# A change to a kernel

A Trainium2 kernel in Tile. Each change is traced through the code before it is run; then its result is given, and at the end why.

## The inputs

From the reference program:

~~~python
kernel_name = 'mk_cond_resid_d4_seqx_r4_c98ce7'
~~~

The reference program's inputs, by name, type and shape:

~~~text
x: float32 [32, 64, 1024]
itok_B_0_15: int32 [32]
itok_B_0_2: int32 [32]
itok_B_0_7: int32 [32]
L0_cond_weights: float32 [16, 64, 64]
L1_cond_W: float32 [1024, 1024]
L1_cond_lora_A: float32 [16, 1024, 16]
L1_cond_lora_B: float32 [16, 16, 1024]
L2_cond_W: float32 [1024, 1024]
L2_cond_lora_A: float32 [5, 1024, 32]
L2_cond_lora_B_w: float32 [1024, 32]
L3_cond_W: float32 [1024, 1024]
L3_cond_Wr: float32 [8, 1024]
L3_cond_A: float32 [8, 16, 1024]
L3_cond_B: float32 [8, 1024, 16]
~~~

## The kernel

This version passes the check below.

~~~python
from contextlib import ExitStack, nullcontext
import concourse.bass as bass
import concourse.tile as tile
from concourse import mybir
from concourse._compat import with_exitstack
from concourse.masks import make_identity
F32 = mybir.dt.float32
F16 = mybir.dt.float16
I32 = mybir.dt.int32
U32 = mybir.dt.uint32
AF = mybir.ActivationFunctionType
ALU = mybir.AluOpType
PSUM = bass.MemoryType.PSUM
P = 128
D = 1024
KC = D // P
NB = 4
HB = 512
HALVES = 2
E, R3 = 8, 16
R1, R2 = 16, 32
HC = E * R3 + E
SX = 16.0
SW = 256.0
POOL_LOW = True
STEPS = ("P1", "P2", "P6", "P7", "P4", "P5", "P3")
@with_exitstack
def kernel_body(ctx: ExitStack, tc, x, idx, cst, w0, wts, a1, b1, a2, b2, a3, b3, out):
    nc = tc.nc
    pool = lambda name, bufs, **kw: ctx.enter_context(tc.tile_pool(name=name, bufs=bufs, **kw))
    const = pool("const", 1)
    raw = pool("raw", 1)
    state = pool("state", 7)
    wring = pool("wring", 2)
    tring = pool("tring", 6)
    stage = pool("stage", 4)
    part = pool("part", 3)
    gat = pool("gath", 1)
    small = pool("small", 2)
    psum = pool("psum", 8, space=PSUM)
    def bank(shape, dtype, name):
        return psum.tile(shape, dtype, tag="b", name=name)
    def block(name):
        return state.tile([P, 4, HB], F32, tag="x", name=name)
    ident = const.tile([P, P], F16, name="ident")
    make_identity(nc, ident)
    idx_sb = const.tile([P, 128], I32, name="idx_sb")
    nc.sync.dma_start(idx_sb, idx)
    cst_sb = const.tile([P, 208], F32, name="cst_sb")
    nc.sync.dma_start(cst_sb, cst)
    eye64 = cst_sb[:, 0:64]
    own1 = const.tile([P, P], F16, name="own1")
    nc.vector.tensor_copy(own1, cst_sb[:, 64:192])
    own1 = own1.rearrange("p (j n) -> p j n", j=1).to_broadcast([P, NB, P])
    own2 = cst_sb[:, 192:194]
    iota8 = cst_sb[:, 200:208]
    offs = const.tile([P, 96], I32, name="offs")
    for lo, hi, rows, col in ((0, 16, 64, 112), (48, 64, 16, 113)):
        nc.vector.tensor_scalar(offs[:, lo:hi], idx_sb[:, lo:hi], rows, None, ALU.mult)
        nc.vector.tensor_tensor(
            offs[:, lo:hi], offs[:, lo:hi], idx_sb[:, col : col + 1].to_broadcast([P, hi - lo]), ALU.add)
    bias = const.tile([P, 16, E], F32, name="bias")
    last_split = [None]
    def hold(dma, until):
        if until is not None:
            how = mybir.DependencyInfo(mybir.DependencyClass.Sync, mybir.DependencyReason.DATA)
            tc.add_manual_dep(dma.ins, until.ins.name, how, reason="loads in the order of need")
        return dma
    def split(src, hi, lo, scale):
        first = nc.scalar.activation(hi, src, AF.Copy, scale=scale)
        nc.vector.scalar_tensor_tensor(lo, src, scale, hi, ALU.mult, ALU.subtract)
        last_split[0] = first
        return first
    def gather(dst, src, col):
        return nc.gpsimd.indirect_dma_start(
            out=dst, out_offset=None, in_=src,
            in_offset=bass.IndirectOffsetOnAxis(ap=offs[:, col : col + 1], axis=0),
        )
    raws = {}
    PIECES = [slice(0, 2 * HB), slice(2 * HB, 4 * HB)]
    def load_raw(ph, name, after=None):
        lam = ph % 3
        i, j = int(name[1]) - 1, int(name[2]) - 1
        t = raw.tile([P, 4 * HB], F32, tag=name, name=f"{name}_{ph}")
        hold(nc.sync.dma_start(t, wts[lam, i * 2 + j]), after)
        if lam == 2 and i == j:
            for k in range(4):
                d = t[:, k * (HB + P) : k * (HB + P) + P]
                nc.gpsimd.tensor_tensor(d, d, ident, ALU.add)
        raws[name] = t
    def sums(ph):
        A11, A12, A21, A22 = (raws[n] for n in ("A11", "A12", "A21", "A22"))
        res = []
        for n, p in enumerate(PIECES):
            nc.gpsimd.tensor_tensor(A11[:, p], A11[:, p], A21[:, p], ALU.subtract)
            s = part.tile([P, 2 * HB], F32, tag="tp", name=f"s2_{ph}_{n}")
            nc.gpsimd.tensor_tensor(s, A22[:, p], A11[:, p], ALU.subtract)
            nc.gpsimd.tensor_tensor(A12[:, p], A12[:, p], s, ALU.subtract)
            res.append(s)
        return res
    def prep_w(g):
        if g >= 6 * len(STEPS):
            return
        ph, st = g // len(STEPS), STEPS[g % len(STEPS)]
        blk = wring.tile([P, 2, 4 * HB], F16, tag="w", name=f"w_{ph}_{st}")
        if st == "P6":
            src = sums(ph)
        else:
            t = raws[{"P1": "A11", "P2": "A12", "P7": "A11", "P4": "A22", "P5": "A21", "P3": "A12"}[st]]
            src = [t[:, p] for p in PIECES]
        for n, p in enumerate(PIECES):
            if st == "P5":
                nc.gpsimd.tensor_tensor(src[n], src[n], raws["A22"][:, p], ALU.add)
            split(src[n], blk[:, 0, p], blk[:, 1, p], -SW if st == "P4" else SW)
        wblk[g] = blk
        if ph < 5:
            for name in {"P7": ("A11",), "P5": ("A22", "A21"), "P3": ("A12",)}.get(st, ()):
                load_raw(ph + 1, name)
    wblk = {}
    X = [[None, None], [None, None]]
    def hl_tile(name):
        return tring.tile([P, 2, 4, HB], F16, tag="t", name=name)
    def split_block(src, name, pool_low=False):
        t = hl_tile(name)
        for p in range(2):
            k = slice(2 * p, 2 * p + 2)
            if pool_low:
                nc.scalar.copy(t[:, 0, k, :], src[:, k, :])
                nc.gpsimd.tensor_tensor(t[:, 1, k, :], src[:, k, :], t[:, 0, k, :], ALU.subtract)
            else:
                split(src[:, k, :], t[:, 0, k, :], t[:, 1, k, :], 1.0)
        return t
    def load_w0(H, q, after=None):
        s = H * 2 + q
        b = gat.tile([P, 2, NB, P], F16, tag="w0", name=f"w0_{s}", bufs=2)
        nc.gpsimd.memset(b, 0.0)
        for j in range(NB):
            g = gat.tile([P, 64], F32, tag="g0", name=f"g0_{s}_{j}", bufs=NB)
            hold(gather(g, w0, s * NB + j), after)
            nc.vector.scalar_tensor_tensor(g, g, SW, eye64, ALU.mult, ALU.add)
            for h in range(2):
                r = slice(h * 64, h * 64 + 64)
                nc.vector.tensor_copy(b[r, 0, j, r], g[r])
                nc.vector.tensor_tensor(b[r, 1, j, r], g[r], b[r, 0, j, r], ALU.subtract)
        return b
    def load_x(H, q, j, after=None):
        t = stage.tile([P, D], F32, tag="st", name=f"x_{H}_{q}_{j}")
        hold(nc.sync.dma_start(t, x[H * 8 + q * 4 + j]), after)
        return t
    def l0_loads(H, q, n=NB, after=None):
        return load_w0(H, q, after), {j: load_x(H, q, j) for j in range(n)}
    def l0(H, q, loaded, halves, first=False):
        w, xs = loaded
        for i in range(2):
            X[i][q] = block(f"x{i}{q}_{H}")
        goal, kept = [X[0][q], X[1][q]], []
        def step(j):
            xx = part.tile([P, 2, D], F16, tag="tp", name=f"xx_{H}_{q}_{j}")
            at = split(xs[j], xx[:, 0], xx[:, 1], SX)
            if first and j < 2:
                xs[j + 2] = load_x(H, q, j + 2, after=at)
            if first and j == 1:
                load_raw(0, "A11", after=at)
            if first and j == 2:
                load_raw(0, "A12", after=at)
            no = slice(j * P, (j + 1) * P)
            for i in range(2):
                ps = bank([P, 4, P], F32, f"l0_{H}_{q}_{j}_{i}")
                for k in range(4):
                    kk = slice((i * 4 + k) * P, (i * 4 + k + 1) * P)
                    nc.tensor.matmul(ps[:, k, :], xx[:, 0, kk], w[:, 0, j, :], start=True, stop=False)
                    nc.tensor.matmul(ps[:, k, :], xx[:, 0, kk], w[:, 1, j, :], start=False, stop=False)
                    nc.tensor.matmul(ps[:, k, :], xx[:, 1, kk], w[:, 0, j, :], start=False, stop=True)
                if halves is not None:
                    split(ps, halves[i][:, 0, :, no], halves[i][:, 1, :, no], 1.0 / SW)
                kept.append((i, no, ps))
            if not first or j == NB - 1:
                for i, no, ps in kept:
                    nc.scalar.activation(goal[i][:, :, no], ps, AF.Copy, scale=1.0 / SW)
                kept.clear()
        return [lambda j=j: step(j) for j in range(NB)]
    chosen = []
    def load_a(H, q, src, rank, col, lab, after=None):
        n = KC * rank
        t = tring.tile([P, 2 * NB * KC, 2 * R2], F16, tag="t", name=f"{lab}_{H}_{q}")
        per = D // n
        for b0 in range(0, 2 * NB, per):
            g = stage.tile([P, D], F32, tag="st", name=f"{lab}f_{H}_{q}_{b0}")
            for b in range(per):
                c = col + (H * 2 + q) * 2 * NB + b0 + b
                with tc.issue_after(chosen[-8].ins) if len(chosen) >= 8 else nullcontext():
                    v = nc.sync.value_load(idx_sb[0:1, c : c + 1], min_val=0, max_val=src.shape[0] - 1)
                    chosen.append(nc.sync.dma_start(
                        g[:, b * n : (b + 1) * n], src[bass.ds(v, 1)].rearrange("b p c -> p (b c)")))
                hold(chosen[-1], after)
            gv = g.rearrange("p (c r) -> p c r", r=rank)
            c = slice(b0 * KC, (b0 + per) * KC)
            split(gv, t[:, c, 0:rank], t[:, c, rank : 2 * rank], SW)
        return t.rearrange("p (b k) r -> p b k r", k=KC)
    def load_b1(H, q, after=None):
        all_ = tring.tile([P, NB, D], F16, tag="t", name=f"b1_{H}_{q}")
        for j in range(NB):
            g = stage.tile([P, D], F32, tag="st", name=f"b1f_{H}_{q}_{j}")
            hold(gather(g, b1, 48 + (H * 2 + q) * NB + j), after)
            t = all_[:, j, :]
            nc.scalar.activation(t, g, AF.Copy, scale=SW)
            nc.vector.scalar_tensor_tensor(t[64:128], g[64:128], SW, t[64:128], ALU.mult, ALU.subtract)
        return all_
    def stack(lab, m):
        st = small.tile([P, NB, P], F16, tag="stk", name=f"stk{lab}", bufs=1)
        v = st.rearrange("p j (a h r) -> p j a h r", a=2, h=2)
        mb = m.rearrange("p j (a r) -> p j a r", a=1).to_broadcast([P, NB, 2, 32])
        nc.vector.tensor_copy(v[:, :, :, 0, :], mb)
        nc.vector.tensor_tensor(v[:, :, :, 1, :], mb, v[:, :, :, 0, :], ALU.subtract)
        return st
    def turn(lab, st, own=None):
        pt = bank([P, NB, P], F16, f"tr{lab}")
        for j in range(NB):
            nc.tensor.transpose(pt[:, j, :], st[:, j, :], ident)
        t = small.tile([P, NB, P], F16, tag="stT", name=f"stT{lab}")
        if own is None:
            nc.vector.tensor_copy(t, pt)
        else:
            nc.vector.tensor_tensor(t, pt, own, ALU.mult)
        return t
    def operand(k, ts):
        return ts[k // 4], k % 4
    def down1_low(H, q, ts, a):
        lab = f"a{H}{q}"
        ps = bank([P, NB, 64], F32, f"dn{lab}")
        for j in range(NB):
            n = slice(j * P, (j + 1) * P)
            o = ps[:, j, :].rearrange("p (b r) -> p b r", b=2)
            for k in range(KC):
                t, kc = operand(k, ts)
                ab = a[:, 2 * j : 2 * j + 2, k, 0 : 2 * R1]
                last = k == KC - 1
                both = lambda **f: nc.tensor.matmul(o, t[:, 0, kc, n], ab, **f)
                one = lambda **f: nc.tensor.matmul(o[:, :, 0:R1], t[:, 1, kc, n], ab[:, :, 0:R1], **f)
                if k == 0:
                    both(start=True, stop=False)
                    one(start=False, stop=False)
                else:
                    one(start=False, stop=False)
                    both(start=False, stop=last)
        pv = ps.rearrange("p j (b h r) -> p (j b) h r", b=2, h=2)
        u = small.tile([P, NB, 32], F32, tag="u", name=f"u{lab}", bufs=1)
        uv = u.rearrange("p j (b r) -> p (j b) r", b=2)
        nc.scalar.activation(uv, pv[:, :, 1, :], AF.Copy, scale=1.0 / SW)
        m = small.tile([P, NB, 32], F32, tag="m", name=f"m{lab}", bufs=1)
        mv = m.rearrange("p j (b r) -> p (j b) r", b=2)
        nc.vector.scalar_tensor_tensor(mv, pv[:, :, 0, :], 1.0 / SW, uv, ALU.mult, ALU.add)
        return stack(lab, m)
    def down2_low(H, q, ts, a):
        lab = f"b{H}{q}"
        ps = bank([P, NB, 64], F32, f"dn{lab}")
        for j in range(NB):
            n = slice(j * P, (j + 1) * P)
            o = ps[:, j, :].rearrange("p (b r) -> p b r", b=2)
            for k in range(KC):
                t, kc = operand(k, ts)
                ah = a[:, 2 * j : 2 * j + 2, k, 0:R2]
                al = a[:, 2 * j : 2 * j + 2, k, R2 : 2 * R2]
                nc.tensor.matmul(o, t[:, 0, kc, n], ah, start=(k == 0), stop=False)
                nc.tensor.matmul(o, t[:, 0, kc, n], al, start=False, stop=False)
                nc.tensor.matmul(o, t[:, 1, kc, n], ah, start=False, stop=(k == KC - 1))
        u = small.tile([P, NB, 32], F32, tag="u", name=f"u{lab}", bufs=1)
        nc.vector.tensor_scalar(u, ps[:, :, 32:64], own2[:, 1:2], None, ALU.mult)
        m = small.tile([P, NB, 32], F32, tag="m", name=f"m{lab}", bufs=1)
        nc.vector.scalar_tensor_tensor(m, ps[:, :, 0:32], own2[:, 0:1], u, ALU.mult, ALU.add)
        return stack(lab, m)
    def router(H, q, j, ts):
        blk = (H * 2 + q) * NB + j
        n = slice(j * P, (j + 1) * P)
        ps = bank([P, HC], F32, f"r_{blk}")
        for k in range(KC):
            t, kc = operand(k, ts)
            nc.tensor.matmul(ps, t[:, 0, kc, n], a3s[:, 0, k, :], start=(k == 0), stop=False)
            nc.tensor.matmul(ps, t[:, 0, kc, n], a3s[:, 1, k, :], start=False, stop=False)
            nc.tensor.matmul(ps, t[:, 1, kc, n], a3s[:, 0, k, :], start=False, stop=(k == KC - 1))
        lg = small.tile([P, E], F32, tag="lg", name=f"lg_{blk}")
        nc.vector.scalar_tensor_tensor(lg, ps[:, P:HC], 1.0 / (SX * SW), bias[:, blk, :], ALU.mult, ALU.add)
        mx = small.tile([P, 8], F32, tag="mx", name=f"mx_{blk}")
        nc.vector.max(out=mx, in_=lg)
        mi = small.tile([P, 8], U32, tag="mi", name=f"mi_{blk}")
        nc.vector.max_index(out=mi, in_max=mx, in_values=lg)
        mf = small.tile([P, 2], F32, tag="mf", name=f"mf_{blk}")
        nc.vector.tensor_copy(mf, mi[:, 0:2])
        ex = small.tile([P, 2], F32, tag="ex", name=f"ex_{blk}")
        nc.vector.tensor_scalar(ex, mx[:, 0:2], mx[:, 0:1], None, ALU.subtract)
        nc.scalar.activation(ex, ex, AF.Exp)
        sm = small.tile([P, 1], F32, tag="sm1", name=f"sm_{blk}")
        nc.vector.tensor_tensor(sm, ex[:, 0:1], ex[:, 1:2], ALU.add)
        nc.vector.reciprocal(sm, sm)
        wt = small.tile([P, 2], F32, tag="wt", name=f"wt_{blk}")
        nc.vector.tensor_scalar(wt, ex, sm, 2.0 / SW, ALU.mult, ALU.mult)
        g1 = small.tile([P, E], F32, tag="g1", name=f"g1_{blk}")
        nc.vector.tensor_scalar(g1, iota8, mf[:, 0:1], wt[:, 0:1], ALU.is_equal, ALU.mult)
        g2 = small.tile([P, E], F32, tag="g2", name=f"g2_{blk}")
        nc.vector.tensor_scalar(g2, iota8, mf[:, 1:2], wt[:, 1:2], ALU.is_equal, ALU.mult)
        nc.vector.tensor_tensor(g1, g1, g2, ALU.add)
        hg = small.tile([P, E, R3], F32, tag="hg", name=f"hg_{blk}")
        nc.vector.tensor_tensor(
            hg, ps[:, 0:P].rearrange("p (e r) -> p e r", e=E),
            g1.rearrange("p (e r) -> p e r", r=1).to_broadcast([P, E, R3]), ALU.mult)
        st = small.tile([P, 2, P], F16, tag="st3", name=f"st3_{blk}", bufs=4)
        hgf = hg.rearrange("p e r -> p (e r)")
        nc.vector.tensor_copy(st[:, 0, :], hgf)
        nc.vector.tensor_tensor(st[:, 1, :], hgf, st[:, 0, :], ALU.subtract)
        return st
    def router_turn(H, q, sts):
        res = []
        for j, st in enumerate(sts):
            blk = (H * 2 + q) * NB + j
            pt = bank([P, 2, P], F16, f"tr3_{blk}")
            for h in range(2):
                nc.tensor.transpose(pt[:, h, :], st[:, h, :], ident)
            t = small.tile([P, 2, P], F16, tag="gT", name=f"gT_{blk}", bufs=4)
            nc.vector.tensor_copy(t, pt)
            res.append(t)
        return res
    def phase(ph, b_ops, avec0, bvec0, at):
        H, lam = ph // 3, ph % 3
        s = 1.0 / SW if lam < 2 else 1.0 / (SX * SW)
        g0 = ph * len(STEPS)
        B11, B21 = b_ops
        ops = {"P1": B11, "P2": B21}
        low, ups, avec, bvec = {}, {}, {0: avec0, 1: None}, {0: bvec0}
        def lora_down(q, ts):
            if lam == 2:
                low[q] = []
                return [lambda j=j: low[q].append(router(H, q, j, ts)) for j in range(NB)]
            return [lambda: low.update({q: (down1_low, down2_low)[lam](H, q, ts, avec[q])})]
        def lora_turn(q):
            ups[q] = router_turn(H, q, low[q]) if lam == 2 else turn(f"{lam}{H}{q}", low[q], own1 if lam == 0 else None)
        def lora_up(ps, i, q, u, last=False):
            f = dict(start=False, stop=last, skip_group_check=True)
            c = slice(i * HB + u * P, i * HB + (u + 1) * P)
            if lam == 0:
                for j in range(NB):
                    nc.tensor.matmul(ps[:, j * P : (j + 1) * P], bvec[q][:, j, c], ups[q][:, j, :], **f)
            elif lam == 1:
                nc.tensor.matmul(ps, b2st[:, c], ups[q].rearrange("p j n -> p (j n)"), **f)
            else:
                c = slice(i * HB, (i + 1) * HB)
                t = ups[q][u]
                f["stop"] = False
                nc.tensor.matmul(ps, t[:, 0, :], b3s[:, 0, c], **f)
                nc.tensor.matmul(ps, t[:, 0, :], b3s[:, 1, c], **f)
                f["stop"] = last
                nc.tensor.matmul(ps, t[:, 1, :], b3s[:, 0, c], **f)
        def unit(ps, step, u, start, lora=None):
            w = wblk[g0 + STEPS.index(step)].rearrange("p h (k o) -> p h k o", k=4)
            t = ops[step]
            c = slice(u * P, (u + 1) * P)
            todo = [(a, b, k) for k in range(4) for a, b in ((0, 0), (0, 1), (1, 0))]
            def product(n):
                a, b, k = todo[n]
                f = dict(start=start and n == 0, stop=n == len(todo) - 1, skip_group_check=not start)
                if lam < 2:
                    nc.tensor.matmul(ps, w[:, a, k, c], t[:, b, k, :], **f)
                else:
                    nc.tensor.matmul(ps, t[:, a, k, c], w[:, b, k, :], **f)
            def close():
                lora_up(ps, *lora, u)
                product(len(todo) - 1)
            for n in range(len(todo) - (lora is not None)):
                product(n)
            return close
        def mm(step, u):
            return bank([P, HB], F32, f"{step}_{ph}_{u}")
        def done(t, i, q, u):
            if lam == 2:
                blk = (H * 2 + q) * NB + u
                nc.sync.dma_start(out[blk, :, i * HB : (i + 1) * HB], t[:, u, :])
        stt = nc.vector.scalar_tensor_tensor
        x11, x12, x21, x22 = X[0][0], X[0][1], X[1][0], X[1][1]
        def add(t, u, ps, base=None):
            base = t if base is None else base
            stt(t[:, u, :], ps, s, base[:, u, :], ALU.mult, ALU.add)
        def copy(t, u, ps):
            nc.scalar.activation(t[:, u, :], ps, AF.Copy, scale=s)
        def copied(name, ps, u, kept={}):
            if u % 2 == 0:
                kept[name] = part.tile([P, 2, HB], F32, tag="tp", name=f"{name}_{ph}_{u}")
            copy(kept[name], u % 2, ps)
            return kept[name][:, u % 2, :]
        prep_w(g0 + 1)
        pa = [mm("P1", u) for u in range(4)]
        c11 = block(f"c11_{ph}")
        todo = at("P1") + lora_down(0, (B11, B21))
        for u in range(4):
            unit(pa[u], "P1", u, True)
            if lam < 2:
                add(c11, u, pa[u], x11)
            else:
                copy(c11, u, pa[u])
            if len(todo) > 3 - u:
                todo.pop(0)()
        while todo:
            todo.pop(0)()
        x12, x22 = X[0][1], X[1][1]
        T1 = block(f"t1_{ph}")
        T4 = block(f"t4_{ph}")
        ops["P6"] = hl_tile(f"T2_{ph}")
        for p in range(2):
            k = slice(2 * p, 2 * p + 2)
            nc.vector.tensor_tensor(T1[:, k, :], x12[:, k, :], x11[:, k, :], ALU.subtract)
            T2 = part.tile([P, 2, HB], F32, tag="tp", name=f"T2f_{ph}_{p}")
            nc.vector.tensor_tensor(T2, x22[:, k, :], T1[:, k, :], ALU.subtract)
            split(T2, ops["P6"][:, 0, k, :], ops["P6"][:, 1, k, :], 1.0)
            nc.gpsimd.tensor_tensor(T4[:, k, :], T2, x21[:, k, :], ALU.subtract)
        prep_w(g0 + 2)
        at("P2")
        pb, close = [None] * 4, [None] * 4
        def closed(u):
            close[u]()
            add(c11, u, pb[u])
            done(c11, 0, 0, u)
        for u in range(4):
            pb[u] = mm("P2", u)
            close[u] = unit(pb[u], "P2", u, True, lora=(0, 0))
            if u == 1:
                lora_turn(0)
            if u > 1:
                closed(u - 2)
        closed(2)
        closed(3)
        ops["P7"] = hl_tile(f"T3_{ph}")
        for p in range(2):
            k = slice(2 * p, 2 * p + 2)
            T3 = part.tile([P, 2, HB], F32, tag="tp", name=f"T3f_{ph}_{p}")
            nc.gpsimd.tensor_tensor(T3, x22[:, k, :], x12[:, k, :], ALU.subtract)
            split(T3, ops["P7"][:, 0, k, :], ops["P7"][:, 1, k, :], 1.0)
        prep_w(g0 + 3)
        B12 = split_block(x12, f"B12_{ph}", POOL_LOW)
        ops["P3"] = B22 = split_block(x22, f"B22_{ph}")
        if avec[1] is None and lam < 2:
            avec[1] = fetch_a(ph, 1)
        c12, c21, c22 = (x12, x21, x22) if lam < 2 else (block(f"c{n}_{ph}") for n in ("12", "21", "22"))
        for u in range(4):
            unit(pa[u], "P6", u, False)
            if lam < 2:
                nc.gpsimd.tensor_tensor(c12[:, u, :], c12[:, u, :], copied("u2", pa[u], u), ALU.add)
            else:
                copy(c12, u, pa[u])
        prep_w(g0 + 4)
        todo = lora_down(1, (B12, B22))
        for u in range(4):
            unit(pa[u], "P7", u, False)
            if lam < 2:
                nc.gpsimd.tensor_tensor(c21[:, u, :], c21[:, u, :], copied("u3", pa[u], u), ALU.add)
            else:
                copy(c21, u, pa[u])
            if todo:
                todo.pop(0)()
        ops["P4"] = split_block(T4, f"T4_{ph}")
        X[0][0], X[1][0], X[0][1], X[1][1] = c11, c21, c12, c22
        prep_w(g0 + 5)
        todo = at("P4")
        ops["P5"] = split_block(T1, f"T1_{ph}")
        if lam == 0:
            bvec[1] = load_b1(H, 1)
        for u in range(4):
            pd = mm("P4", u)
            close = unit(pd, "P4", u, True, lora=(1, 0))
            if u == 0:
                lora_turn(1)
            close()
            add(c21, u, pd)
            done(c21, 1, 0, u)
            lora_up(pa[u], 1, 1, u, last=True)
            if lam < 2:
                add(c22, u, pa[u])
            else:
                copy(c22, u, pa[u])
            if todo:
                todo.pop(0)()
        prep_w(g0 + 6)
        todo = at("P5")
        pe = [mm("P5", u) for u in range(4)]
        for u in range(4):
            unit(pe[u], "P5", u, True)
            add(c22, u, pe[u])
            done(c22, 1, 1, u)
            if todo:
                todo.pop(0)()
        prep_w(g0 + 7)
        for u in range(4):
            unit(pe[u], "P3", u, False, lora=(0, 1))()
            add(c12, u, pe[u])
            done(c12, 0, 1, u)
    def fetch_a(ph, q, after=None):
        if ph % 3 == 0:
            return load_a(ph // 3, q, a1, R1, 16, "a1", after)
        if ph % 3 == 1:
            return load_a(ph // 3, q, a2, R2, 64, "a2", after)
    def first_ops(H):
        return hl_tile(f"B11_{H * 3}"), hl_tile(f"B21_{H * 3}")
    nxt = {"ops": first_ops(0)}
    for step in l0(0, 0, l0_loads(0, 0, 2), nxt["ops"], first=True):
        step()
    at = last_split[0]
    prep_w(0)
    second = l0_loads(0, 1)
    nxt["a"] = fetch_a(0, 0, at)
    load_raw(0, "A21", at)
    load_raw(0, "A22", at)
    nxt["b"] = load_b1(0, 0, at)
    b2st = const.tile([P, D], F16, name="b2st")
    b3s = const.tile([P, 2, D], F16, name="b3s")
    a3s = const.tile([P, 2, KC, HC], F16, name="a3s")
    def load_lora_b2():
        g = stage.tile([P, D], F32, tag="st", name="b2f")
        nc.sync.dma_start(g, b2)
        nc.scalar.activation(b2st, g, AF.Copy, scale=SW)
        nc.vector.scalar_tensor_tensor(b2st[64:128], g[64:128], SW, b2st[64:128], ALU.mult, ALU.subtract)
    def load_last_lora():
        g = stage.tile([P, D], F32, tag="st", name="b3f")
        nc.scalar.dma_start(g, b3)
        split(g, b3s[:, 0, :], b3s[:, 1, :], SW)
        for h in range(2):
            g = stage.tile([P, KC // 2 * HC], F32, tag="st", name=f"a3f_{h}")
            kk = slice(h * KC // 2, (h + 1) * KC // 2)
            nc.scalar.dma_start(g, a3[:, kk, :].rearrange("p k c -> p (k c)"))
            gv = g.rearrange("p (k c) -> p k c", c=HC)
            split(gv, a3s[:, 0, kk, :], a3s[:, 1, kk, :], SW)
        lang = const.tile([P, 16], F32, name="lang")
        nc.vector.tensor_copy(lang, idx_sb[:, 96:112])
        for j in range(16):
            nc.vector.tensor_scalar(bias[:, j, :], iota8, lang[:, j : j + 1], 5.0, ALU.is_equal, ALU.mult)
    for ph in range(6):
        def at(where):
            if where == "P1" and ph == 0:
                return l0(0, 1, second, None)
            if where == "P2" and ph == 1:
                load_last_lora()
            if where == "P2" and ph == 2:
                nxt["x"] = l0_loads(1, 0, after=last_split[0])
            if where == "P4" and ph == 0:
                load_lora_b2()
            if where == "P4" and ph == 2:
                nxt["ops"] = first_ops(1)
                steps = l0(1, 0, nxt["x"], nxt["ops"])
                nxt["a"] = fetch_a(3, 0)
                return steps
            if where == "P5" and ph < 5:
                if ph % 3 < 2:
                    nxt["ops"] = split_block(X[0][0], f"B11_{ph + 1}"), split_block(X[1][0], f"B21_{ph + 1}")
                    nxt["a"], nxt["b"] = fetch_a(ph + 1, 0), None
                else:
                    steps = l0(1, 1, l0_loads(1, 1, after=last_split[0]), None)
                    nxt["b"] = load_b1(1, 0)
                    return steps
            return []
        phase(ph, nxt["ops"], nxt["a"], nxt["b"], at)
def _constants():
    import numpy as np
    p = np.arange(128)
    c = np.zeros((128, 208), np.float32)
    c[p, p % 64] = SW
    half = p // 64
    c[:, 64:192] = ((p // 16 % 2)[:, None] == half[None, :])
    c[:, 192] = (half == 0) * 0.5 / SW
    c[:, 193] = (half == 1) * 0.5 / SW
    c[:, 200:208] = np.arange(8)
    return c
def kernel(x, itok_B_0_15, itok_B_0_2, itok_B_0_7, L0_cond_weights, L1_cond_W, L1_cond_lora_A, L1_cond_lora_B,
           L2_cond_W, L2_cond_lora_A, L2_cond_lora_B_w, L3_cond_W, L3_cond_Wr, L3_cond_A, L3_cond_B):
    import numpy as np
    import concourse.bacc as bacc
    from concourse.bass_utils import run_bass_kernel_spmd
    i15, i2, i7 = (np.asarray(a).astype(np.int32) for a in (itok_B_0_15, itok_B_0_2, itok_B_0_7))
    pair = lambda i: np.repeat(i.reshape(16, 2).T, 64, axis=0)
    every = lambda i: np.broadcast_to(i[None, :], (128, 32))
    quad = lambda i: np.tile(np.repeat(i.reshape(16, 2).T, 16, axis=0), (4, 1))
    p = np.arange(128, dtype=np.int32)[:, None]
    pad = np.concatenate([p % 64, p % 16] * 8, axis=1)
    idx = np.concatenate([pair(i15), every(i15), quad(i15), every(i2), pair(i7), pad], axis=1)
    f = lambda a: np.asarray(a)
    blocks = lambda w: w.reshape(2, 4, 128, 2, 512).transpose(3, 0, 2, 1, 4).reshape(4, 128, 2048)
    down = lambda a, n, r: a.reshape(n, 8, 128, r).transpose(0, 2, 1, 3).reshape(n * 128, 8 * r)
    a3 = np.concatenate([f(L3_cond_A).reshape(128, 1024), f(L3_cond_Wr)], axis=0)
    arrays = {
        "x": f(x).reshape(16, 128, 1024),
        "idx": idx,
        "cst": _constants(),
        "w0": f(L0_cond_weights).reshape(16 * 64, 64),
        "wts": np.stack([blocks(f(L1_cond_W)), blocks(f(L2_cond_W).T), blocks(f(L3_cond_W).T)]),
        "a1": down(f(L1_cond_lora_A), 16, 16).reshape(16, 128, 128),
        "b1": f(L1_cond_lora_B).reshape(256, 1024),
        "a2": down(f(L2_cond_lora_A), 5, 32).reshape(5, 128, 256),
        "b2": np.tile(f(L2_cond_lora_B_w).T, (4, 1)),
        "a3": a3.T.reshape(8, 128, 136).transpose(1, 0, 2),
        "b3": f(L3_cond_B).transpose(0, 2, 1).reshape(128, 1024),
    }
    arrays = {f"in_{k}": np.ascontiguousarray(v) for k, v in arrays.items()}
    nc = bacc.Bacc("TRN2", target_bir_lowering=False, num_devices=1)
    args = [nc.dram_tensor(k, v.shape, mybir.dt.from_np(v.dtype), kind="ExternalInput").ap() for k, v in arrays.items()]
    out = nc.dram_tensor("out_0", (16, 128, 1024), F32, kind="ExternalOutput").ap()
    with tile.TileContext(nc, schedule_with_timeline_sim=True) as tc:
        kernel_body(tc, *args, out)
    r = run_bass_kernel_spmd(nc, [arrays], core_ids=[0])
    return np.asarray(r.results[0]["out_0"]).reshape(32, 64, 1024)
~~~

## The check

Each version is built for the chip and then run in the instruction-level simulator with its race detector on. The run must end, and the outputs must be finite and agree with the reference within bounds. A version can fail by a data race, a semaphore race, a deadlock, NaN or inf, wrong values, a read of memory that it has not written, or a refusal by the build. The simulator fills memory that was never written with NaN and refuses most reads of bytes that still belong to an earlier tile. Tile gives a tile its slot at its first write; tiles of one tag take their slots in the order in which the code first writes them, while other ready work may be reordered; a deadlock over slots is found when the kernel is built. The race detector takes semaphore waits and drains, with what follows from them, as order. Queue order serves between TensorE's matmuls and transposes, except in the row-tile case below; on another engine it does not order a compute instruction's write after an earlier compute instruction's read, whatever the distance. It also counts as data races, when nothing orders them, two engines on one PSUM bank and 32-partition quadrant, reads included; two matmuls from different row tiles of one tiling mode into one bank and quadrant; and two Pool instructions in which different Q7 cores both read or both write the same 16 partitions, the cores being counted from each operand's start partition. A wait on an engine's compute instruction covers its earlier compute instructions. Most reads of SBUF or PSUM bytes last written under another tensor's name are refused, padding included.

## Change 1, to the kernel above

~~~diff
--- before.py
+++ after.py
@@ -149,36 +149,55 @@
         return t
     def l0_loads(H, q, n=NB, after=None):
         return load_w0(H, q, after), {j: load_x(H, q, j) for j in range(n)}
-    def l0(H, q, loaded, halves, first=False):
+    def l0(H, q, loaded, halves):
         w, xs = loaded
         for i in range(2):
             X[i][q] = block(f"x{i}{q}_{H}")
-        goal, kept = [X[0][q], X[1][q]], []
+        goal, xx, ps = [X[0][q], X[1][q]], {}, {}
+        def split_x(j):
+            xx[j] = part.tile([P, 2, D], F16, tag="tp", name=f"xx_{H}_{q}_{j}")
+            return split(xs[j], xx[j][:, 0], xx[j][:, 1], SX)
+        def product(j, i):
+            p = ps[j, i] = bank([P, 4, P], F32, f"l0_{H}_{q}_{j}_{i}")
+            for k in range(4):
+                kk = slice((i * 4 + k) * P, (i * 4 + k + 1) * P)
+                nc.tensor.matmul(p[:, k, :], xx[j][:, 0, kk], w[:, 0, j, :], start=True, stop=False)
+                nc.tensor.matmul(p[:, k, :], xx[j][:, 0, kk], w[:, 1, j, :], start=False, stop=False)
+                nc.tensor.matmul(p[:, k, :], xx[j][:, 1, kk], w[:, 0, j, :], start=False, stop=True)
+        def take_halves(j, i):
+            no = slice(j * P, (j + 1) * P)
+            split(ps[j, i], halves[i][:, 0, :, no], halves[i][:, 1, :, no], 1.0 / SW)
+        def take(j, i):
+            nc.scalar.activation(goal[i][:, :, j * P : (j + 1) * P], ps[j, i], AF.Copy, scale=1.0 / SW)
         def step(j):
-            xx = part.tile([P, 2, D], F16, tag="tp", name=f"xx_{H}_{q}_{j}")
-            at = split(xs[j], xx[:, 0], xx[:, 1], SX)
-            if first and j < 2:
+            split_x(j)
+            for i in range(2):
+                product(j, i)
+                if halves is not None:
+                    take_halves(j, i)
+                take(j, i)
+        if (H, q) != (0, 0):
+            return [lambda j=j: step(j) for j in range(NB)]
+        for j in range(NB + 1):
+            if j < NB:
+                at = split_x(j)
+            if j < 2:
                 xs[j + 2] = load_x(H, q, j + 2, after=at)
-            if first and j == 1:
+            if j == 1:
                 load_raw(0, "A11", after=at)
-            if first and j == 2:
+            if j == 2:
                 load_raw(0, "A12", after=at)
-            no = slice(j * P, (j + 1) * P)
-            for i in range(2):
-                ps = bank([P, 4, P], F32, f"l0_{H}_{q}_{j}_{i}")
-                for k in range(4):
-                    kk = slice((i * 4 + k) * P, (i * 4 + k + 1) * P)
-                    nc.tensor.matmul(ps[:, k, :], xx[:, 0, kk], w[:, 0, j, :], start=True, stop=False)
-                    nc.tensor.matmul(ps[:, k, :], xx[:, 0, kk], w[:, 1, j, :], start=False, stop=False)
-                    nc.tensor.matmul(ps[:, k, :], xx[:, 1, kk], w[:, 0, j, :], start=False, stop=True)
-                if halves is not None:
-                    split(ps, halves[i][:, 0, :, no], halves[i][:, 1, :, no], 1.0 / SW)
-                kept.append((i, no, ps))
-            if not first or j == NB - 1:
-                for i, no, ps in kept:
-                    nc.scalar.activation(goal[i][:, :, no], ps, AF.Copy, scale=1.0 / SW)
-                kept.clear()
-        return [lambda j=j: step(j) for j in range(NB)]
+            if j > 0:
+                product(j - 1, 0)
+                take_halves(j - 1, 0)
+            if j == 3:
+                prep_w(0)
+        for j in range(NB):
+            product(j, 1)
+            take_halves(j, 1)
+        for j in range(NB):
+            take(j, 0)
+            take(j, 1)
     chosen = []
     def load_a(H, q, src, rank, col, lab, after=None):
         n = KC * rank
@@ -498,10 +517,8 @@
     def first_ops(H):
         return hl_tile(f"B11_{H * 3}"), hl_tile(f"B21_{H * 3}")
     nxt = {"ops": first_ops(0)}
-    for step in l0(0, 0, l0_loads(0, 0, 2), nxt["ops"], first=True):
-        step()
+    l0(0, 0, l0_loads(0, 0, 2), nxt["ops"])
     at = last_split[0]
-    prep_w(0)
     second = l0_loads(0, 1)
     nxt["a"] = fetch_a(0, 0, at)
     load_raw(0, "A21", at)
~~~

### Trace

1. The diff, hunk by hunk.
- Hunk 1a: `l0` loses `first`; its body is cut into `split_x`, `product`, `take_halves`, `take`. Tags: "tp" (`part`, 3 slots), "b" (`psum`, 8 banks), "t" (`halves`), "x" (`goal`).
- Hunk 1b: for (H, q) other than (0, 0), `step(j)` calls `take(j, i)` inside the `i` loop, where the old code copied after both products.
- Hunk 1c: for (0, 0) a new inline order: a loop j = 0..4 with `split_x(j)`, the held loads, `product(j - 1, 0)`, `take_halves(j - 1, 0)`, `prep_w(0)` at j = 3; then all `product(j, 1)`; then all `take`.
- Hunk 2: the caller runs `l0(0, 0, ...)` directly, and `prep_w(0)` leaves the caller. `at = last_split[0]` stays.

2. The other three calls (hunk 1b). `step(j)` writes `xx[j]` and, for each `i`, runs 12 matmuls into one bank of [128, 4, 128] fp32, which is 2048 bytes per partition, splits it when `halves` is given, and copies it with `take`. The slices `kk` and `no` and the scales `SX` and `1.0 / SW` are the same expressions as before. ScalarE in `take` and VectorE in `split` both read `ps[j, i]`; the builder serializes two engines on one bank within a tensor, and each `ps[j, i]` is one tensor on one bank. `xx[j]` has its last reader in `product(j, 1)` of the same step, so one "tp" slot per step is enough. `ps` and `xx` are dicts local to each call. These calls hold no more slots than before.

3. The (0, 0) loop by hand, as the code writes it.
- j = 0: `split_x(0)` writes `xx[0]`; `load_x` of block 2.
- j = 1: `split_x(1)` writes `xx[1]`; `load_x` of block 3; `load_raw(0, "A11")`; `product(0, 0)`; `take_halves(0, 0)`.
- j = 2: `split_x(2)` writes `xx[2]`; `load_raw(0, "A12")`; `product(1, 0)`; halves.
- j = 3: `split_x(3)` writes `xx[3]`; `product(2, 0)`; halves; `prep_w(0)`.
- j = 4: no split; `product(3, 0)`; halves.
- Second loop: `product(0, 1)` to `product(3, 1)` with their halves.
- Third loop: eight `take` copies.
`xs[2]` and `xs[3]` exist before `split_x(2)` and `split_x(3)` read them. `product(j - 1, 0)` reads `xx[j - 1]`, written one trip earlier. `raws["A11"]` is set at j = 1, before `prep_w(0)` looks it up for step "P1". Every name is written before its first read.

4. Slots of tag "tp". The pool is `part = pool("part", 3)` and `xx[j] = part.tile([P, 2, D], F16, tag="tp", ...)` gives no `bufs` of its own, so three slots serve. In the old code each `xx` was read by both `i = 0` and `i = 1` inside its own step and was then free. Now `xx[j]` is read by `product(j, 0)` and again by `product(j, 1)` in the second loop. `xx[0]`, `xx[1]`, `xx[2]` take the three slots. `xx[3]` is a fourth tile, and its first write, the `nc.scalar.activation` in `split`, needs a release. The earliest release is that of `xx[0]`, whose last reader is in `product(0, 1)`. Can `product(0, 1)` run before `xx[3]` is written?

5. What `product(0, 1)` needs. Its data inputs are `xx[0]` and `w[:, :, 0, :]`, both ready early. Its output is a new tile from `bank`, which is `psum.tile(shape, dtype, tag="b", name=name)`. All PSUM tiles share tag "b". Tiles of one tag are first written in the order in which the code writes them. From step 3 that order is `ps[0,0]`, `ps[1,0]`, `ps[2,0]`, `ps[3,0]`, `ps[0,1]`, `ps[1,1]`, `ps[2,1]`, `ps[3,1]`. So the first matmul into `ps[0,1]` comes after the first matmul into `ps[3,0]`. That matmul is `nc.tensor.matmul(p[:, k, :], xx[j][:, 0, kk], w[:, 0, j, :], start=True, stop=False)` with j = 3, k = 0, and it reads `xx[3][:, 0, 0:128]`. The freedom to reorder other ready work does not reach these two writes, since both are first writes under tag "b".

6. The chain, closed. The write of `xx[3]` needs a free "tp" slot. A slot is freed only after `product(0, 1)`, `product(1, 1)` or `product(2, 1)` completes. The first writes of `ps[0,1]`, `ps[1,1]` and `ps[2,1]` all follow the first write of `ps[3,0]`. The first write of `ps[3,0]` needs `xx[3]`. No tile of tag "tp" is written before `xx[0]`, so no fourth slot or earlier release exists; `prep_w(0)` handles "P1", which takes `src = [t[:, p] for p in PIECES]` from `raws` and uses no "tp" tile. Free banks do not help, because the obstacle is the order of first writes and not the number of banks. The cycle holds on every schedule: four tiles must be live at once in three slots.

7. PSUM count in the new order. Eight tiles `ps[j, i]` stay live until the third loop, and the pool has 8 banks. The old first call kept the same eight in `kept` until j = 3. No other "b" tile is written between them, and the `take` copies need only "x" tiles, two of seven slots. The banks fit exactly.

8. Tag "st", four slots. `xs[0..3]` are four tiles, each released after its split. The holds on `load_x(.., 2)`, `load_x(.., 3)`, "A11" and "A12" point at the splits of j = 0, 1, 1, 2, which precede the blocked write. No second cycle arises here.

9. The moved `prep_w(0)` and `at`. `prep_w(0)` splits "A11" into a "w" tile; `wblk` is bound before `l0` is called, so `wblk[g] = blk` works. Its `split` overwrites `last_split[0]`, but later `take_halves` calls overwrite it again, and `at` ends as the activation of `take_halves(3, 1)`, the same instruction that the old last step left there. `take` does not touch `last_split`. The held loads of `fetch_a(0, 0, at)`, "A21", "A22" and `load_b1` are not needed by anything that precedes `at`.

10. Values and coverage, for completeness. `halves[i][:, :, :, no]` and `goal[i][:, :, no]` are written for all j in 0..3 and both i, with unchanged scales. Pool sizes and tile shapes are unchanged, so space is the same. The arithmetic would match the old kernel if the schedule existed.

11. Weighing. Names, slices, banks and holds all close. One fault remains: `xx[3]` needs a fourth "tp" slot while the three holders are released only by products that tag "b" orders behind `product(3, 0)`, which itself reads `xx[3]`. It is certain on every schedule and comes before any race or value could show. A deadlock over slots is found when the kernel is built, so the forecast is a deadlock reported at the build, in the first call of `l0`.

Verdict before the run: it deadlocks (chance of passing: 7 in 100).

### Result

The version deadlocked.

~~~text
DeadlockException: Deadlock detected!
Tile w0_2_2676 (needed by I-2677, InstMemset from kernel.py::136) is waiting for a slot of tag 'w0' of pool 'gath' (bufs=2); all of that tag's slots are held by w0_0_104, w0_1_301.
Tile A11_1_844 (needed by I-845, InstDMACopy from kernel.py::85) is waiting for a slot of tag 'A11' of pool 'raw' (bufs=1); all of that tag's slots are held by A11_0_158.
Tile A12_1_1287 (needed by I-1288, InstDMACopy from kernel.py::85) is waiting for a slot of tag 'A12' of pool 'raw' (bufs=1); all of that tag's slots are held by A12_0_178.
Tile xx_0_0_3_195 (needed by I-196, InstActivation from kernel.py::70) is waiting for a slot of tag 'tp' of pool 'part' (bufs=3); all of that tag's slots are held by xx_0_0_0_148, xx_0_0_1_153, xx_0_0_2_175.
Tile x_0_1_3_345 (needed by I-346, InstDMACopy from kernel.py::148) is waiting for a slot of tag 'st' of pool 'stage' (bufs=4); all of that tag's slots are held by x_0_0_3_156, x_0_1_0_339, x_0_1_1_341, x_0_1_2_343.
If the tiles on a line above must be live at the same time, raise bufs= for their tag or give some of them another tag.
  line 618, in kernel: with tile.TileContext(nc, schedule_with_timeline_sim=True) as tc:
~~~

## Trying a fix

Steps 4 to 6 found this. The message's fourth line is that cycle: `xx_0_0_3_195` waits for tag `tp` (bufs=3), held by `xx_0_0_0_148`, `xx_0_0_1_153` and `xx_0_0_2_175`. `product(0, 1)` must precede `product(3, 0)`; a fourth buffer would cost 4096 bytes per partition.

~~~diff
--- before.py
+++ after.py
@@ -180,4 +180,7 @@
             return [lambda j=j: step(j) for j in range(NB)]
         for j in range(NB + 1):
+            if j == 3:
+                product(0, 1)
+                take_halves(0, 1)
             if j < NB:
                 at = split_x(j)
@@ -193,5 +196,5 @@
             if j == 3:
                 prep_w(0)
-        for j in range(NB):
+        for j in range(1, NB):
             product(j, 1)
             take_halves(j, 1)
~~~

First writes of tag `b` now run `ps[0,0]`, `ps[1,0]`, `ps[0,1]`, `ps[2,0]`, `ps[3,0]`, then the other three. `product(0, 1)` needs only `xx[0]`, so its slot frees before `xx[3]` is written. Eight banks still serve eight tiles, no space is added, and `at` still ends on `take_halves(3, 1)`. A later slot cycle or a race hidden by the deadlock is the remaining, smaller risk. Chance of passing: 87 in 100.

The patched version passed the check.

The run confirms that the slot cycle is gone and nothing else fails; the patched version was not run on a chip. The patch cures the fault, giving up `product(0, 1)` and its halves' place in the late loop. "The message's fourth line is that cycle" is false: it is the fourth line beginning "Tile", and shows only the wait. "must precede" is too strong: by step 6, `product(1, 1)` or `product(2, 1)` moved ahead would also free a slot. "`product(0, 1)` needs only `xx[0]`" leaves out `w[:, :, 0, :]`, which step 5 names and which is ready early.

## Why change 1 failed

The deciding rule is the check's own: tiles of one tag are first written in the order in which the code writes them. It orders the releasing products of tag "tp" behind `product(3, 0)`. The message shows the wait; the closing link comes from that rule and the code, not from a skill page. The original kernel was safe because both `i` products of one `xx` stood in the same step.

On a chip. The build stops while the instructions are being ordered, so no program exists and nothing reaches a chip.

The trace in hindsight. The forecast was right. Steps 4 to 6 decided it and hold. The message confirms the waiting tile and the three holders that step 4 counted; the link through tag "b" in step 5 rests on the check's stated rule and is not printed in the message. Step 2 rested on the builder serializing ScalarE and VectorE on one bank, and step 7 on eight tiles fitting eight banks; the patched version keeps both and passed, which bears them out for the simulator. The patch touches only the "tp" cycle and the build then went through, so the waits on "st", "w0", "A11" and "A12" could not end only because of that cycle.

To carry over. When a change postpones the last reader of a tile, count the tiles of that tag live at once against `bufs`. If there are more than `bufs`, check that a releasing reader can run before the waiting tile is written. It cannot where it needs that tile through its data, or where it writes a tile that its own tag orders behind a consumer of the waiting tile.
